# A change to a kernel

A Trainium2 kernel in raw Bass. Each change is traced through the code before it is run; then its result is given, and at the end why.

## The inputs

From the reference program:

~~~python
kernel_name = 'mk_sandwich_d1_jaxref_r8_5a1ea3'
~~~

The reference program's inputs, by name, type and shape:

~~~text
L0_attn_x: float32 [8, 512, 128]
L0_attn_ln_gamma: float32 [128]
L0_attn_ln_beta: float32 [128]
L0_attn_w_qkv: float32 [128, 3072]
L0_attn_w_out: float32 [1024, 128]
L0_ffn_centroids: float32 [8, 128]
L0_ffn_ln_g: float32 [8, 128]
L0_ffn_ln_b: float32 [8, 128]
L0_ffn_w1: float32 [8, 512, 128]
L0_ffn_b1: float32 [8, 512]
L0_ffn_w2: float32 [8, 128, 512]
L0_ffn_b2: float32 [8, 128]
~~~

## The kernel

This version passes the check below. Parts that the changes do not touch are left out, as marked.

~~~python
from contextlib import ExitStack
import numpy as np
import concourse.bass as bass
from concourse import mybir
F32 = mybir.dt.float32
F32R = mybir.dt.float32r
I32 = mybir.dt.int32
U32 = mybir.dt.uint32
ALU = mybir.AluOpType
ACT = mybir.ActivationFunctionType
AX = mybir.AxisListType
B, N, D = 8, 512, 128
H, DH = 16, 64
E, F = 8, 512
P = 128
EPS = 1e-5
SCALE = DH ** -0.5
NP = H // 2
PAIRS = B * NP
KT = N // P
TILES = B * KT
HALF = DH // 2
WC = 2 * P
FC = F // P
AHEAD = 5
BEHIND = 5
# ... lines 27 to 32 left out
def sandwich_program(nc, x, wqk, wv, wo, rope, gb, cent_t, eg, eb, w1t, b1, w2t, b2, out):
# ... lines 34 to 37 left out
    with ctx:
        def sem(name):
            return ctx.enter_context(nc.semaphore(name))
        def keep(name, shape, dt=F32):
            return ctx.enter_context(nc.sbuf_tensor(name, shape, dt))
# ... lines 43 to 46 left out
        nothing = keep("nothing", [P, D])
# ... lines 48 to 71 left out
        def at(name, shape, dt=F32):
            return attn.enter_context(nc.sbuf_tensor(name, shape, dt))
        probs = at("probs", [P, 2, 2, KT, N])
        psums = at("psums", [P, 2, 2, N])
# ... lines 76 to 78 left out
        wqk_all = at("wqk_all", [P, NP, 2 * WC], F32R)
        wqk_st = at("wqk_st", [P, 2, 2 * WC], F32R)
        wv_st = at("wv_st", [P, 2, 2 * DH])
        wo_st = at("wo_st", [P, 2, D])
        xt_st = at("xt_st", [P, N])
        kk = at("kk", [P, 2, 2, 2, N], F32R)
        qq = at("qq", [P, 2, 2, 2, N], F32R)
        vals = at("vals", [P, 2, KT, 2 * DH])
        rope_c = at("rope_c", [P, 2, N])
        rope_s = at("rope_s", [P, 2, N])
        rope_w = at("rope_w", [P, 2, N])
        roped = at("roped", [P, 2, N])
        cs = at("cs", [P, 3, N])
        mxp = at("mxp", [P, P])
# ... lines 93 to 96 left out
        rden = at("rden", [P, N])
        onorm = at("onorm", [P, N])
        xraw = at("xraw", [P, D])
# ... lines 100 to 107 stand in the diff
            return ffn.enter_context(nc.sbuf_tensor(name, shape, dt))
        b1s = ff("b1s", [P, E, F])
        b2s = ff("b2s", [P, E, D])
        cmp = ff("cmp", [P, E, TILES])
# ... lines 112 to 130 left out
        bank = [ctx.enter_context(nc.psum_tensor(f"bank{i}", [P, 512], F32)) for i in range(4)]
        st_ps = ctx.enter_context(nc.psum_tensor("st_ps", [P, 2, N], F32))
        mx_ps = ctx.enter_context(nc.psum_tensor("mx_ps", [P, 2, N], F32))
# ... lines 134 to 140 stand in the diff
        s_gc = sem("s_gc")
        s_clear = sem("s_clear")
        s_ew = sem("s_ew")
# ... lines 144 to 146 left out
        p_rstd = sem("p_rstd")
        p_g = sem("p_g")
        p_tr = sem("p_tr")
# ... lines 150 to 159 stand in the diff
        hi_done = sem("hi_done")
        lo_done = sem("lo_done")
        v_read = sem("v_read")
        max_mm = sem("max_mm")
        max_read = sem("max_read")
# ... lines 165 to 167 left out
        exp_done = sem("exp_done")
        av_done = sem("av_done")
        o_copied = sem("o_copied")
        pool_sum = sem("pool_sum")
# ... lines 172 to 180 left out
        out_read = sem("out_read")
# ... lines 182 to 194 left out
        q_route = sem("q_route")
# ... lines 196 to 223 left out
        def ge(eng, s, v):
            if isinstance(v, int) and v <= 0:
                return
            eng.wait_ge(s, v)
        def pairs(eng, body):
            body(0, True, False)
            body(1, True, False)
            with eng.Fori(2, BEHIND) as m:
                body(m, True, False)
# ... lines 233 to 241 stand in the diff
            def one(t, u):
                step(t, u % NB, lambda d: not isinstance(t, int) or 0 <= t + d < SLOTS)
            end = (SLOTS - NB) // NB
            for t in range(-3, NB + 1):
                one(t, t % NB)
            with eng.Fori(1, end) as m:
# ... lines 248 to 251 left out
        def turn(t, u):
            return t // NB if isinstance(t, int) else (t - u) // NB
# ... lines 254 to 257 left out
        def _(sp):
            def load_x(T):
                ge(sp, p_v, 4 * T - 2)
                src = x_t[T] if isinstance(T, int) else x_t[bass.ds(T, 1)].rearrange("o p d -> p (o d)")
                sp.dma_start(xraw[:, :], src).then_inc(x_in, 16)
# ... lines 263 to 288 stand in the diff
                sp.wait_ge(rope_read, 4 * j + 4)
                for q in range(4):
                    to, fr = q * HALF, (q ^ 1) * HALF
                    sp.dma_start(rope_w[to:to + HALF, :, :], rope_s[fr:fr + HALF, :, :]).then_inc(swap_in, 16)
            def den_spread(n):
                sp.wait_ge(den_copied, n + 1)
                for h in range(2):
                    sp.dma_start(den_row[h:h + 1, :], den_sb[h * DH:h * DH + 1, :]).then_inc(den_out, 16)
                sp.wait_ge(den_out, 32 * (n + 1))
                sp.dma_start(den8[:, :], den_row.rearrange("h (p c) -> (h p) c", c=8)).then_inc(den8_in, 16)
            def rden_spread(n):
# ... lines 300 to 303 left out
                for h in range(2):
                    sp.dma_start(rden[h * DH:(h + 1) * DH, :], rden_row[h:h + 1, :].to_broadcast([DH, N])).then_inc(rden_in, 16)
            def load_q(Q):
# ... lines 307 to 343 stand in the diff
            sp.wait_ge(q_scat, 16 * (TILES - BEHIND))
            for k in range(BEHIND):
                sp.dma_start(pay[:, k, X1:X1 + D], x_t[TILES - BEHIND + k]).then_inc(q_in, 16)
            rden_spread(PAIRS - 1)
            sp.wait_ge(out_read, PAIRS)
# ... lines 349 to 353 left out
            sp.wait_ge(q_scat, 16 * TILES)
# ... lines 355 to 371 left out
        def _(pool):
            g = nc.gpsimd
            order = [0]
            def link(ins):
                order[0] += 1
                ins.then_inc(s_gc, 1)
# ... lines 378 to 399 left out
            def rstd(src, dst, stat, own, done, i):
                pool.wait_ge(stat, i + 1)
                g.tensor_tensor(dst, src, eps[:, :], ALU.add).then_inc(own, 1)
# ... lines 403 to 406 left out
            def q_rs(Q, i, k=0):
                rstd(stats[:, k, 7:8], rstd_q[:, k, 0:1], q_stat, q_g, q_rstd, Q * 3 + i)
            def low_x(T):
                pool.wait_ge(p_hi, T + 1)
                at_ = bass.ds(T % RING * P, P)
# ... lines 412 to 446 stand in the diff
                ge(pool, out_mm, n)
                g.tensor_tensor(onorm[:, :], osb[:, r, :], rden[:, :], ALU.mult).then_inc(o_norm, 1)
            def scatter(k=0):
                g.indirect_dma_start(out=rows, out_offset=bass.IndirectOffsetOnAxis(ap=pos[:, k:k + 1], axis=0),
                                     in_=pay[:, k, :], in_offset=None).then_inc(q_scat, 16)
            def body(m, prep, post):
                first = isinstance(m, int) and m == 0
                last = isinstance(m, int) and m == TILES - 1
# ... lines 455 to 462 stand in the diff
                        q_rs(Q, 0)
# ... lines 464 to 482 stand in the diff
            for i in range(3):
                for k in range(BEHIND):
                    pool.wait_ge(q_stat, 3 * (TILES - BEHIND) + i * BEHIND + k + 1)
                    g.tensor_tensor(rstd_q[:, k, 0:1], stats[:, k, 7:8], eps[:, :], ALU.add).then_inc(q_g, 1)
                    pool.wait_ge(q_g, 3 * (TILES - BEHIND) + i * BEHIND + k + 1)
                    g.tensor_tensor(rstd_q[:, k, 0:1], rstd_q[:, k, 0:1], minus_half[:, :], ALU.pow).then_inc(q_rstd, 1)
            for k in range(BEHIND):
                pool.wait_ge(q_route, TILES - BEHIND + k + 1)
                scatter(k)
            pool.wait_ge(out_read, PAIRS)
# ... lines 493 to 500 left out
            def step(t, u, on):
# ... lines 502 to 504 left out
                if on(-1):
                    w = (u - 1) % NB
                    pool.wait_ge(f_stat, t)
                    g.tensor_tensor(frs[:, w, 0:1], fst[:, w, 7:8], eps[:, :], ALU.add).then_inc(f_g, 1)
# ... lines 509 to 515 left out
                if on(-2):
                    w = (u - 2) % NB
                    pool.wait_ge(f_norm, t - 1)
                    g.tensor_tensor(ores[:, w, :], yrow[:, w, :], rest_in[:, w, X1 - XS:X1 - XS + D], ALU.add)\
                     .then_inc(f_res, 1)
            slots(pool, step)
        @block.scalar
# ... lines 523 to 542 stand in the diff
                act.wait_ge(av_done, n + 1)
                ge(act, o_norm, n - 1)
                a.activation(osb[:, r, :], o_ps[:, :], ACT.Copy).then_inc(o_copied, 1)
            def copy_den(n):
                act.wait_ge(den_mm, n + 1)
# ... lines 548 to 561 stand in the diff
                        ins = a.activation(kk[half, r, c, h, :], roped[half, 1, :], ACT.Copy)
                    ins.then_inc(hi_done, 1)
            def exps(n, r, kt):
                for h in range(2):
# ... lines 566 to 572 stand in the diff
                a.activation(rt[:, k, 1:2], rt[:, k, 0:1], ACT.Exp, scale=-1.0).then_inc(q_ea, 1)
            def body(m, prep, post):
                first = isinstance(m, int) and m == 0
                last = isinstance(m, int) and m == TILES - 1
                for r in range(2):
                    n = 2 * m + r
# ... lines 579 to 602 stand in the diff
            for k in range(BEHIND):
                exp_alpha(TILES - BEHIND + k, k)
            def step(t, u, on):
# ... lines 606 to 611 left out
        def _(dve):
# ... lines 613 to 628 left out
            def p_mean():
                aggregate(pst, p_stat)
            def p_third(T):
# ... lines 632 to 640 stand in the diff
                v.memset(kk[DH:P, r, 1, 0, :].bitcast(F32), 0.0)
                v.memset(kk[0:DH, r, 1, 1, :].bitcast(F32), 0.0).then_inc(s_clear, 1)
            v.memset(acc[:, :, :], 0.0).then_inc(s_clear, 1)
            dve.wait_ge(s_clear, 3)
            for r in range(2):
                v.memset(kk[DH:DH + KT, r, 1, 0, :].bitcast(F32), 1.0)
                v.memset(kk[0:KT, r, 1, 1, :].bitcast(F32), 1.0).then_inc(s_clear, 1)
            dve.wait_ge(s_const, 32)
            dve.wait_ge(s_gconst, 1)
            for T in range(AHEAD):
                p_first(T)
                p_stats(T, 0)
                p_mean()
                p_second(T)
# ... lines 655 to 664 stand in the diff
                v.tensor_tensor(rope_c[:, t, :], ps[:, :], cs[:, 0, :], ALU.mult).then_inc(rope_read, 1)
            def lay_max(j, r):
                dve.wait_ge(t_done, j + 1)
                ge(dve, st_mm, 8 * (j - 1))
                for h, half in ((0, slice(DH, P)), (1, slice(0, DH))):
                    v.tensor_tensor(qq[half, r, 1, h, :].rearrange("p (k n) -> p k n", k=KT),
                                    aux_ps[half, 0:P].rearrange("p (o n) -> p o n", o=1).to_broadcast([DH, KT, P]),
                                    cs[half, 2, :].rearrange("p (k n) -> p k n", k=KT), ALU.mult)\
                     .then_inc(mask_done, 1)
            def low_parts(j, r):
                dve.wait_ge(hi_done, 6 * j + 4)
                ge(dve, st_mm, 8 * (j - 1))
                for h in range(2):
                    half = slice(h * DH, (h + 1) * DH)
                    v.tensor_tensor(qq[half, r, 1, h, :], roped[half, 0, :], qq[half, r, 0, h, :].bitcast(F32),
                                    ALU.subtract).then_inc(lo_done, 1)
                dve.wait_ge(hi_done, 6 * j + 6)
                for h in range(2):
                    half = slice(h * DH, (h + 1) * DH)
# ... lines 684 to 695 stand in the diff
                v.reciprocal(rden8[:, :], den8[:, :]).then_inc(den_recip, 1)
            def add_out(n, b):
                dve.wait_ge(out_mm, n + 1)
                ge(dve, out_read, n)
                here = acc[:, :, :].rearrange("p t d -> p (t d)")[:, bass.ds(b % 2 * N, N)]
                v.tensor_tensor(here, here, scr1[:, :], ALU.add).then_inc(out_read, 1)
            def q_tile(Q, k, at_, num):
# ... lines 703 to 705 left out
                here = acc[:, :, :].rearrange("p t d -> p (t d)")[:, bass.ds(Q % RING * D, D)]
                def mine(i, ins):
                    ins.then_inc(q_v, 1)
# ... lines 709 to 713 left out
                def a0(added):
                    dve.wait_ge(out_read, added)
                    ge(dve, q_scat, 16 * Q if k == 0 else 16 * (TILES - BEHIND))
                    stat(here, st, q_v)
                def a1():
                    dve.wait_ge(q_rstd, num(0) + 1)
                    mine(2, v.tensor_scalar(tm, here, st[:, 6:7], rs, ALU.subtract, ALU.mult))
                    dve.wait_ge(q_in, 16 * (Q + 1) if k == 0 and not isinstance(Q, int) or k == 0 and Q < TILES - BEHIND else 16 * TILES)
                    v.tensor_tensor(xa, xa, tm, ALU.add).then_inc(q_v, 1)
# ... lines 723 to 725 left out
                def a2():
# ... lines 727 to 729 left out
                    dve.wait_ge(q_xs, Q + 1)
# ... lines 731 to 737 left out
                def expert(c, ready):
                    dve.wait_ge(q_aff, ready)
                    af = aux_ps[:, c:c + E]
                    v.tensor_reduce(rt[:, k, 0:1], af, AX.X, ALU.max).then_inc(q_mx, 1)
                    dve.wait_ge(q_mx, Q + 1)
# ... lines 743 to 746 left out
                def place(c, ready):
                    dve.wait_ge(q_ea, Q + 1)
# ... lines 749 to 754 left out
                    v.tensor_tensor(base[:, :], base[:, :], aux_ps[:, c + E:c + 2 * E], ALU.add)
                    v.tensor_scalar(token[:, :], token[:, :], float(P), None, ALU.add)
                    mine(14, v.tensor_tensor(ra[:, k, 1, :], ra[:, k, 0, :], oh[:, k, :], ALU.mult))
                    mine(15, v.tensor_reduce(rt[:, k, 4:5], ra[:, k, 1, :], AX.X, ALU.add))
                    v.tensor_copy(pos[:, k:k + 1], rt[:, k, 4:5]).then_inc(q_route, 1)
                return a0, a1, a2, a3, copy_xs, expert, place, stats_of, mean
            def body(m, prep, post):
                first = isinstance(m, int) and m == 0
                last = isinstance(m, int) and m == TILES - 1
                T, Q = m + AHEAD, m - BEHIND
                if post:
                    a0, a1, a2, a3, copy_xs, expert, place, stats_of, mean = q_tile(
                        Q, 0, lambda i: Q * Q_STEPS + i, lambda i: Q * 3 + i)
                n, r = 2 * m, 0
                def both(i, between):
                    if prep and i < 2:
                        p_stats(T, i)
                    if post:
                        stats_of(i)
                    between()
                    if prep and i < 2:
# ... lines 776 to 836 stand in the diff
            add_out(PAIRS - 1, B - 1)
            done = TILES - BEHIND
            tiles = [q_tile(done + k, k, lambda i, k=k: done * Q_STEPS + AT[i][k], lambda i, k=k: done * 3 + i * BEHIND + k)
                     for k in range(BEHIND)]
            AT, count = {}, 0
            for part_ in ((1,), (2, 3, 4, 5), (6,), (7,), (8, 9, 10), (11, 12, 13, 14, 15)):
                for k in range(BEHIND):
# ... lines 844 to 846 left out
            for i in range(3):
                for t in tiles:
                    t[i](PAIRS) if i == 0 else t[i]()
# ... lines 850 to 861 left out
            def link(ins):
                steps[0] += 1
                ins.then_inc(r_v, 1)
# ... lines 865 to 869 left out
            dve.wait_ge(q_route, TILES)
# ... lines 871 to 896 left out
            v.tensor_scalar(fpos[:, :], base[:, :], part[:, 0:1], None, ALU.add).then_inc(s_route, 1)
# ... lines 898 to 901 left out
            def step(t, u, on):
# ... lines 903 to 907 left out
                if on(-1):
# ... lines 909 to 911 left out
                    def mine(i, ins):
                        ins.then_inc(f_v, 1)
# ... lines 914 to 923 left out
                    v.scalar_tensor_tensor(out=y, in0=rest_in[:, w, 0:D], scalar=rest_in[:, w, REST - XS:REST - XS + 1],
                                           in1=y, op0=ALU.mult, op1=ALU.add).then_inc(f_v, 1)
# ... lines 926 to 935 left out
                if on(2):
                    w = (u + 2) % NB
                    v.tensor_scalar(xte[:, w, :], bank[w][:, 0:P], egb[:, 0, bass.ds(e, 1)],
                                    egb[:, 1, bass.ds(e, 1)], ALU.mult, ALU.add).then_inc(fxt[w], 1)
# ... lines 940 to 942 left out
                if on(1):
# ... lines 944 to 946 left out
                    v.tensor_tensor(hrow[:, w, :], bank[w][:, :], b1s[:, bass.ds(e, 1), :].rearrange("p o f -> p (o f)"),
                                    ALU.add).then_inc(fhb[w], 1)
            slots(dve, step)
        @block.tensor
        def _(pe):
            t_ = nc.tensor
            def p_turn(T):
                pe.wait_ge(p_v, 4 * T + 4)
                t_.transpose(aux_ps[:, 0:P], xn[:, 1, :], ident[:, :]).then_inc(p_tr, 1)
            pe.wait_ge(s_gconst, 1)
            for T in range(AHEAD):
                ge(pe, p_xt, T)
                p_turn(T)
            def qk_cols(r, part_, kind):
                c0 = part_ * WC + kind * P
                return wqk_st[:, r, c0:c0 + P]
            def project(r, b, kind):
                ps = (scr0, scr1)[kind]
                cols = bass.ds(b % 2 * N, N)
# ... lines 966 to 999 stand in the diff
                if kt == 0:
                    pe.wait_ge(mask_done, 2 * n + 2)
                for h in range(2):
                    ge(pe, exp_done, 8 * n + 2 * kt + h - 1)
                    ks = slice(kt * P, (kt + 1) * P)
                    t_.matmul(st_ps[:, h, :], kk[:, r, 0, h, ks], qq[:, r, 0, h, :], start=True, stop=False)
                    t_.matmul(st_ps[:, h, :], kk[:, r, 1, h, ks], qq[:, r, 1, h, :], start=False, stop=True)\
                      .then_inc(st_mm, 1)
            def weigh(n, r, kt):
                if kt == 0:
                    pe.wait_ge(v_read, n + 1)
                    ge(pe, o_copied, n)
                pe.wait_ge(exp_done, 8 * n + 2 * kt + 2)
                for h in range(2):
                    ins = t_.matmul(o_ps[h * DH:(h + 1) * DH, :], vals[:, r, kt, h * DH:(h + 1) * DH],
                                    probs[:, r, h, kt, :], start=(kt == 0), stop=(kt == KT - 1))
                if kt == KT - 1:
# ... lines 1017 to 1023 stand in the diff
            def project_out(n, half, r, reads):
                pe.wait_ge(o_norm, n + 1)
                pe.wait_ge(wo_in[r], 16 * (half + 1))
                pe.wait_ge(rope_read, reads)
                ge(pe, out_read, n)
                for k in range(KT):
                    ins = t_.matmul(scr1[:, k * P:(k + 1) * P], onorm[:, k * P:(k + 1) * P], wo_st[:, r, :],
                                    start=True, stop=True)
                ins.then_inc(out_mm, 1)
            def q_turn(Q, k=0):
                pe.wait_ge(q_xs, Q + 1)
                t_.transpose(aux_ps[:, 0:P], pay[:, k, XS:XS + D], ident[:, :]).then_inc(q_xst, 1)
            def q_affinity(Q, k=0, c=0):
                pe.wait_ge(q_xsc, Q + 1)
                t_.matmul(aux_ps[:, c:c + E], xst[:, k, :], cts[:, :], start=True, stop=True).then_inc(q_aff, 1)
            def q_ranks(Q):
                pe.wait_ge(q_oh, Q + 1)
                t_.matmul(aux_ps[:, 0:E], upper[:, :], oh[:, 0, :], start=True, stop=True)
                t_.matmul(aux_ps[:, E:2 * E], ones[:, :], oh[:, 0, :], start=True, stop=True).then_inc(q_rank, 1)
            def body(m, prep, post):
                first = isinstance(m, int) and m == 0
                last = isinstance(m, int) and m == TILES - 1
                T, Q = m + AHEAD, m - BEHIND
# ... lines 1047 to 1103 stand in the diff
            denominators(end, 1, 2 * PAIRS)
            project_out(end - 1, TILES - 1, 0, 4 * PAIRS)
            project_out(end, TILES - 1, 1, 4 * PAIRS)
            pe.wait_ge(den_copied, PAIRS)
            done = TILES - BEHIND
            for k in range(BEHIND):
                ge(pe, q_xsc, done + k)
                q_turn(done + k, k)
            pe.wait_ge(q_xsc, TILES)
            for k in range(BEHIND):
                q_affinity(done + k, k, k * 2 * E)
            pe.wait_ge(q_oh, TILES)
            for k in range(BEHIND):
                t_.matmul(aux_ps[:, k * 2 * E:k * 2 * E + E], upper[:, :], oh[:, k, :], start=True, stop=True)
                t_.matmul(aux_ps[:, k * 2 * E + E:(k + 1) * 2 * E], ones[:, :], oh[:, k, :], start=True, stop=True)\
# ... lines 1119 to 1123 left out
            def step(t, u, on):
                if on(2):
# ... lines 1126 to 1128 left out
                    t_.transpose(bank[w][:, 0:P], xh_in[:, w, :], ident[:, :]).then_inc(ft[w], 1)
# ... lines 1130 to 1135 left out
                if on(0):
                    pe.wait_ge(fhb[u], turn(t, u) + 1)
                    for c in range(FC):
                        ins = t_.transpose(bank[u][:, c * P:(c + 1) * P], hrow[:, u, c * P:(c + 1) * P], ident[:, :])
                    ins.then_inc(fht[u], 1)
                if on(-1):
# ... lines 1142 to 1145 left out
                    for c in range(FC):
                        ins = t_.matmul(z_ps[w], hcol[:, w, c, :],
                                        w2s[:, bass.ds(e, 1), c, :].rearrange("p o d -> p (o d)"), start=(c == 0), stop=(c == FC - 1))
                    ins.then_inc(fz[w], 1)
# ... lines 1150 to 1188 left out
~~~

## The check

Each version is built for the chip and then run in the instruction-level simulator with its race detector on. The run must end, and the outputs must be finite and agree with the reference within bounds. A version can fail by a data race, a semaphore race, a deadlock, NaN or inf, wrong values, a read of memory that it has not written, or a refusal by the build. The simulator fills memory that was never written with NaN and refuses most reads of bytes that still belong to an earlier tile.

## Change 1, to the kernel above

~~~diff
--- before.py
+++ after.py
@@ -100,8 +100,7 @@
         xn = at("xn", [P, 2, D])
         pst = at("pst", [P, 8])
         prs = at("prs", [P, 2])
-        w_land = psums[:, :].rearrange("p r h n -> p (r h) n")
-        LAND = 4
+        w_land = psums[:, :].rearrange("p r h (a n) -> p (r h a) n", n=WC)
         attn.close()
         ffn = ExitStack()
         def ff(name, shape, dt=F32):
@@ -134,7 +133,7 @@
         scr0, scr1, o_ps, aux_ps = bank
         z_ps = [ps[:, h, 0:D] for ps in (mx_ps, st_ps) for h in range(2)]
         s_const = sem("s_const")
-        s_w = [sem(f"s_w{i}") for i in range(LAND)]
+        s_w = [sem(f"s_w{i}") for i in range(NP)]
         s_whi = sem("s_whi")
         s_wlo = sem("s_wlo")
         s_gconst = sem("s_gconst")
@@ -150,10 +149,12 @@
         p_xt = sem("p_xt")
         p_hi = sem("p_hi")
         p_lo = sem("p_lo")
-        stage_in = [sem("stage_in0"), sem("stage_in1")]
+        qk_in = [sem("qk_in0"), sem("qk_in1")]
+        wv_in = [sem("wv_in0"), sem("wv_in1")]
         xt_in = sem("xt_in")
         wo_in = [sem("wo_in0"), sem("wo_in1")]
-        pe_proj = sem("pe_proj")
+        qk_proj = sem("qk_proj")
+        v_proj = sem("v_proj")
         rope_read = sem("rope_read")
         swap_in = sem("swap_in")
         rope_added = sem("rope_added")
@@ -233,9 +234,12 @@
             body(BEHIND, True, True)
             with eng.Fori(BEHIND + 1, TILES - AHEAD) as m:
                 body(m, True, True)
-            with eng.Fori(TILES - AHEAD, TILES - 1) as m:
+            with eng.Fori(TILES - AHEAD, TILES - 2) as m:
                 body(m, False, True)
+            body(TILES - 2, False, True)
             body(TILES - 1, False, True)
+        def m_is(m, value):
+            return isinstance(m, int) and m == value
         def batch(m):
             return m // KT
         def slots(eng, step):
@@ -263,26 +267,21 @@
             load_x(0)
             sp.dma_start(cs[:, :, :], rope.rearrange("c p n -> p c n")).then_inc(s_const, 16)
             sp.dma_start(gbs[:, :], gb).then_inc(s_const, 16)
-            for p in range(LAND):
-                sp.dma_start(w_land[:, p, 0:WC], wqk[p]).then_inc(s_w[p], 16)
+            for p in range(NP):
+                sp.dma_start(w_land[:, p, :], wqk[p]).then_inc(s_w[p], 16)
             for T in range(1, AHEAD):
                 load_x(T)
-            for p in range(LAND, NP):
-                sp.wait_ge(s_whi, p - LAND + 1)
-                sp.wait_ge(s_wlo, p - LAND + 1)
-                sp.dma_start(w_land[:, p - LAND, 0:WC], wqk[p]).then_inc(s_w[p - LAND], 16)
-            sp.wait_ge(s_whi, NP)
-            sp.wait_ge(s_wlo, NP)
-            def stage(j, r, p, early):
-                if not early:
-                    sp.wait_ge(pe_proj, 3 * j - 3)
-                sp.dma_start(wqk_st[:, r, :].bitcast(F32), wqk_all[:, p, :].bitcast(F32)).then_inc(stage_in[r], 16)
-                sp.dma_start(wv_st[:, r, :], wv[p]).then_inc(stage_in[r], 16)
+            def stage_qk(j, r, p):
+                ge(sp, qk_proj, 2 * j - 2)
+                sp.dma_start(wqk_st[:, r, :].bitcast(F32), wqk_all[:, p, :].bitcast(F32)).then_inc(qk_in[r], 16)
+            def stage_v(j, r, p):
+                ge(sp, v_proj, j - 1)
+                sp.dma_start(wv_st[:, r, :], wv[p]).then_inc(wv_in[r], 16)
             def stage_out(j, r, p):
                 ge(sp, out_mm, j - 1)
                 sp.dma_start(wo_st[:, r, :], wo[p]).then_inc(wo_in[r], 16)
             def stage_x(m):
-                ge(sp, pe_proj, 6 * m)
+                ge(sp, v_proj, 2 * m)
                 sp.wait_ge(p_xt, KT * batch(m) + KT)
                 sp.dma_start(xt_st[:, :], xt[:, bass.ds(batch(m) % 2 * N, N)]).then_inc(xt_in, 16)
             def swap(j):
@@ -307,37 +306,50 @@
                 ge(sp, q_scat, 16 * Q)
                 sp.dma_start(pay[:, 0, X1:X1 + D], x_t[bass.ds(Q, 1)].rearrange("o p d -> p (o d)")).then_inc(q_in, 16)
             def body(m, prep, post):
+                first = isinstance(m, int) and m == 0
+                last = isinstance(m, int) and m == TILES - 1
+                half = NP // 2
                 for r in range(2):
                     n = 2 * m + r
-                    first = isinstance(m, int) and m == 0
-                    last = isinstance(m, int) and m == TILES - 1
                     if not r and prep:
                         load_x(m + AHEAD)
                     if not r and post:
                         load_q(m - BEHIND)
-                    if not (last and r):
-                        swap(n + 1)
+                    if not last:
+                        swap(n + 2)
                     if not (first and not r):
                         den_spread(n - 1)
-                    if not last:
-                        if not r:
-                            stage_x(m + 1)
-                        stage(n + 2, r, (m + 1) % (NP // 2) * 2 + r, False)
+                    if r and not last:
+                        stage_x(m + 1)
+                    if not (isinstance(m, int) and m >= TILES - 2):
+                        stage_qk(n + 4, r, (m + 2) % half * 2 + r)
                     if not first:
-                        half = m + r - 1
-                        stage_out(n - 1, 1 - r, half % (NP // 2) * 2 + 1 - r)
+                        stage_out(n - 1, 1 - r, (m + r - 1) % half * 2 + 1 - r)
+                    if not (last or m_is(m, TILES - 2) and r):
+                        stage_v(n + 3, 1 - r, (m + 1 + r) % half * 2 + 1 - r)
                     if not (first and not r):
                         rden_spread(n - 1)
             for n in (0, 1):
-                stage(n, n, n, True)
+                sp.wait_ge(s_whi, n + 1)
+                sp.wait_ge(s_wlo, n + 1)
+                stage_qk(n, n, n)
+            stage_x(0)
+            for n in (0, 1):
+                stage_v(n, n, n)
                 stage_out(n, n, n)
-            stage_x(0)
+            swap(0)
+            for n in (2, 3):
+                sp.wait_ge(s_whi, NP)
+                sp.wait_ge(s_wlo, NP)
+                stage_qk(n, n - 2, n)
+                if n == 2:
+                    swap(1)
+                    stage_v(2, 0, 2)
             sp.dma_start(w1s[:, :, :], w1t.rearrange("e d f -> d e f")).then_inc(s_ew, 16)
             sp.dma_start(w2s[:, :, :, :], w2t.rearrange("e (c p) d -> p e c d", p=P)).then_inc(s_ew, 16)
             sp.dma_start(egb[:, 0, :], eg).then_inc(s_ew, 16)
             sp.dma_start(egb[:, 1, :], eb).then_inc(s_ew, 16)
             sp.dma_start(cts[:, :], cent_t).then_inc(s_ew, 16)
-            swap(0)
             pairs(sp, body)
             den_spread(PAIRS - 1)
             stage_out(PAIRS - 1, 1, NP - 1)
@@ -412,35 +424,31 @@
                 g.tensor_tensor(xt_lo[:, at_], xt[:, at_], xt_hi[:, at_].bitcast(F32), ALU.subtract).then_inc(p_lo, 1)
             def low_weights(p):
                 pool.wait_ge(s_whi, p + 1)
-                g.tensor_tensor(wqk_all[:, p, WC:2 * WC], w_land[:, p % LAND, 0:WC], wqk_all[:, p, 0:WC].bitcast(F32),
+                g.tensor_tensor(wqk_all[:, p, WC:2 * WC], w_land[:, p, :], wqk_all[:, p, 0:WC].bitcast(F32),
                                 ALU.subtract).then_inc(s_wlo, 1)
             for T in range(AHEAD):
                 p_rs(T, 0)
                 p_rs(T, 1)
                 low_x(T)
-                if T < LAND:
+                if T < 2:
                     low_weights(T)
-            for p in range(LAND, NP):
+            for p in range(2, NP):
                 low_weights(p)
             def add_rope(j):
                 pool.wait_ge(swap_in, 64 * (j + 1))
-                for t in range(2):
-                    ge(pool, hi_done, 6 * (j - 1) + 4 + 2 * t)
-                    ge(pool, lo_done, 4 * (j - 1) + 2 + 2 * t)
-                    g.tensor_tensor(roped[:, t, :], rope_c[:, t, :], rope_w[:, t, :], ALU.add)\
-                     .then_inc(rope_added, 1)
+                ge(pool, hi_done, 6 * j)
+                ge(pool, lo_done, 4 * j)
+                g.tensor_tensor(roped[:, :, :], rope_c[:, :, :], rope_w[:, :, :], ALU.add).then_inc(rope_added, 1)
             def add_probs(n, r, kt, routed=None):
                 if kt == 1:
                     ge(pool, den_mm, n - 1)
-                for h in range(2):
-                    if h and routed is not None:
-                        pool.wait_ge(q_route, routed)
-                    pool.wait_ge(exp_done, 8 * n + 2 * kt + h + 1)
-                    if kt > 1:
-                        pool.wait_ge(pool_sum, 6 * n + 2 * (kt - 2) + h + 1)
-                    first = probs[:, r, h, 0, :] if kt == 1 else psums[:, r, h, :]
-                    g.tensor_tensor(psums[:, r, h, :], first, probs[:, r, h, kt, :], ALU.add)\
-                     .then_inc(pool_sum, 1)
+                else:
+                    pool.wait_ge(pool_sum, 3 * n + kt - 1)
+                if routed is not None:
+                    pool.wait_ge(q_route, routed)
+                pool.wait_ge(exp_done, 8 * n + 2 * kt + 2)
+                first = probs[:, r, :, 0, :] if kt == 1 else psums[:, r, :, :]
+                g.tensor_tensor(psums[:, r, :, :], first, probs[:, r, :, kt, :], ALU.add).then_inc(pool_sum, 1)
             def normalise(n, r):
                 pool.wait_ge(rden_in, 32 * (n + 1))
                 pool.wait_ge(o_copied, n + 1)
@@ -455,8 +463,6 @@
                 T, Q = m + AHEAD, m - BEHIND
                 for r in range(2):
                     n = 2 * m + r
-                    if not (last and r):
-                        add_rope(n + 1)
                     if not r and prep:
                         p_rs(T, 0)
                     if not r and post:
@@ -464,19 +470,22 @@
                     if not first:
                         normalise(n - 2, r)
                     add_probs(n, r, 1)
-                    if r and prep:
-                        low_x(T)
-                    add_probs(n, r, 2)
                     if not r and post:
                         q_rs(Q, 1)
                     if not r and prep:
                         p_rs(T, 1)
-                    add_probs(n, r, 3, Q + 1 if r and post else None)
+                    if not last:
+                        add_rope(n + 2)
+                    add_probs(n, r, 2)
+                    if r and prep:
+                        low_x(T)
                     if not r and post:
                         q_rs(Q, 2)
+                    add_probs(n, r, 3, Q + 1 if r and post else None)
                     if r and post:
                         scatter()
             add_rope(0)
+            add_rope(1)
             pairs(pool, body)
             normalise(PAIRS - 2, 0)
             normalise(PAIRS - 1, 1)
@@ -523,20 +532,20 @@
         def _(act):
             a = nc.scalar
             def high_weights(p):
-                act.wait_ge(s_w[p % LAND], 16 * (p // LAND + 1))
-                a.activation(wqk_all[:, p, 0:WC], w_land[:, p % LAND, 0:WC], ACT.Copy).then_inc(s_whi, 1)
+                act.wait_ge(s_w[p], 16)
+                a.activation(wqk_all[:, p, 0:WC], w_land[:, p, :], ACT.Copy).then_inc(s_whi, 1)
             def high_x(T):
                 act.wait_ge(p_xt, T + 1)
                 at_ = bass.ds(T % RING * P, P)
                 a.activation(xt_hi[:, at_], xt[:, at_], ACT.Copy).then_inc(p_hi, 1)
             for T in range(AHEAD):
-                if T < LAND:
+                if T < 2:
                     high_weights(T)
                 high_x(T)
-            for p in range(LAND, NP):
+            for p in range(2, NP):
                 high_weights(p)
             def copy_v(j, r):
-                act.wait_ge(pe_proj, 3 * j + 3)
+                act.wait_ge(v_proj, j + 1)
                 ge(act, av_done, j - 1)
                 a.activation(vals[:, r].rearrange("p k d -> p (k d)"), scr0[:, :], ACT.Copy).then_inc(v_read, 1)
             def copy_o(n, r):
@@ -548,14 +557,13 @@
                 ge(act, den_out, 32 * n)
                 a.activation(den_sb[:, :], aux_ps[:, :], ACT.Copy).then_inc(den_copied, 1)
             def split_q(j, r):
-                act.wait_ge(rope_added, 2 * j + 1)
+                act.wait_ge(rope_added, j + 1)
                 ge(act, st_mm, 8 * (j - 1))
                 for h in range(2):
                     src = roped[h * DH:(h + 1) * DH, 0, :]
                     a.activation(qq[0:DH, r, 0, h, :], src, ACT.Copy).then_inc(hi_done, 1)
                     a.activation(qq[DH:P, r, 0, h, :], src, ACT.Copy).then_inc(hi_done, 1)
             def split_k(j, r):
-                act.wait_ge(rope_added, 2 * j + 2)
                 for h in range(2):
                     half = slice(h * DH, (h + 1) * DH)
                     for c in range(2):
@@ -566,7 +574,7 @@
                     act.wait_ge(st_mm, 8 * n + 2 * kt + h + 1)
                     if kt == 0 and h == 0:
                         ge(act, av_done, n - 1)
-                        ge(act, pool_sum, 6 * (n - 1))
+                        ge(act, pool_sum, 3 * (n - 1))
                     a.activation(probs[:, r, h, kt, :], st_ps[:, h, :], ACT.Exp, scale=SCALE).then_inc(exp_done, 1)
             def exp_alpha(Q, k=0):
                 act.wait_ge(q_mx, Q + 1)
@@ -579,24 +587,26 @@
                     more = not (last and r)
                     if not (first and not r):
                         copy_o(n - 1, 1 - r)
+                    exps(n, r, 0)
+                    if not (first and not r):
                         copy_den(n - 1)
+                    exps(n, r, 1)
                     if more:
                         copy_v(n + 1, 1 - r)
-                    exps(n, r, 0)
-                    if more:
-                        split_q(n + 1, 1 - r)
-                    exps(n, r, 1)
-                    if more:
-                        split_k(n + 1, 1 - r)
                     if r and prep:
                         high_x(m + AHEAD)
                     exps(n, r, 2)
                     exps(n, r, 3)
+                    if not last:
+                        split_q(n + 2, r)
+                        split_k(n + 2, r)
                     if r and post:
                         exp_alpha(m - BEHIND)
             split_q(0, 0)
             split_k(0, 0)
             copy_v(0, 0)
+            split_q(1, 1)
+            split_k(1, 1)
             pairs(act, body)
             copy_o(PAIRS - 1, 1)
             copy_den(PAIRS - 1)
@@ -632,9 +642,11 @@
                 dve.wait_ge(p_rstd, 2 * T + 2)
                 ge(dve, p_tr, T)
                 v.tensor_scalar(xn[:, 1, :], xn[:, 0, :], pst[:, 6:7], prs[:, 1:2], ALU.subtract, ALU.mult).then_inc(p_v, 1)
-            def p_fourth(T, projected):
+            def p_fourth(T, m):
                 dve.wait_ge(p_tr, T + 1)
-                ge(dve, pe_proj, projected)
+                if m is not None:
+                    dve.wait_ge(qk_proj, 4 * m + 4)
+                    dve.wait_ge(xt_in, 16 * (m + 1))
                 v.tensor_scalar(xt[:, bass.ds(T % RING * P, P)], aux_ps[:, 0:P], gbs[:, 0:1], gbs[:, 1:2],
                                 ALU.mult, ALU.add).then_inc(p_xt, 1)
             for r in range(2):
@@ -655,10 +667,10 @@
                 p_stats(T, 1)
                 p_mean()
                 p_third(T)
-                p_fourth(T, 0)
+                p_fourth(T, None)
             def rope_products(j, t):
-                dve.wait_ge(pe_proj, 3 * j + t + 1)
-                ge(dve, rope_added, 2 * j - 1 + t)
+                dve.wait_ge(qk_proj, 2 * j + t + 1)
+                ge(dve, rope_added, j)
                 ge(dve, swap_in, 64 * j)
                 ps = (scr0, scr1)[t]
                 v.tensor_tensor(rope_s[:, t, :], ps[:, :], cs[:, 1, :], ALU.mult).then_inc(rope_read, 1)
@@ -684,12 +696,12 @@
                     under = slice((1 - h) * DH, (2 - h) * DH)
                     v.tensor_tensor(kk[under, r, 0, h, :], roped[half, 1, :], kk[half, r, 0, h, :].bitcast(F32),
                                     ALU.subtract).then_inc(lo_done, 1)
-            def maxima(j, qt):
-                if qt == 0:
+            def maxima(j, i):
+                if i == 0:
                     ge(dve, t_done, j)
-                dve.wait_ge(max_mm, 4 * j + qt + 1)
-                v.tensor_reduce(mxp[:, :].rearrange("p (h c) -> p h c", h=2)[:, :, qt],
-                                mx_ps[:, :, :], AX.X, ALU.max).then_inc(max_read, 1)
+                dve.wait_ge(max_mm, 8 * j + i + 1)
+                column = i % 2 * DH + i // 2
+                v.tensor_reduce(mxp[:, column:column + 1], mx_ps[:, i % 2, :], AX.X, ALU.max).then_inc(max_read, 1)
             def recip(n):
                 dve.wait_ge(den8_in, 16 * (n + 1))
                 ge(dve, rden_out, 16 * n)
@@ -776,61 +788,76 @@
                         p_mean()
                     if post:
                         mean()
-                rope_products(n + 1, 0)
-                rope_products(n + 1, 1)
                 lay_max(n, r)
+                if not last:
+                    rope_products(n + 2, 0)
+                    rope_products(n + 2, 1)
+                maxima(n + 1, 0)
+                maxima(n + 1, 1)
                 if not first:
                     recip(n - 1)
                 if prep:
                     p_first(T)
                 if post:
                     a0(2 * m - 2)
-                both(0, lambda: low_parts(n + 1, 1 - r))
+                both(0, lambda: maxima(n + 1, 2))
+                maxima(n + 1, 3)
                 if post:
                     a1()
                 if prep:
                     p_second(T)
-                both(1, lambda: maxima(n + 1, 0))
-                maxima(n + 1, 1)
+                both(1, lambda: maxima(n + 1, 4))
+                maxima(n + 1, 5)
                 if post:
                     a2()
                 if prep:
                     p_third(T)
-                both(2, lambda: maxima(n + 1, 2))
+                both(2, lambda: maxima(n + 1, 6))
                 if not first:
                     add_out(n - 2, batch(m - 1))
-                maxima(n + 1, 3)
+                maxima(n + 1, 7)
+                if not last:
+                    low_parts(n + 2, r)
                 if post:
                     a3()
                 n, r = 2 * m + 1, 1
+                lay_max(n, r)
                 if not last:
-                    rope_products(n + 1, 0)
-                    rope_products(n + 1, 1)
-                lay_max(n, r)
+                    rope_products(n + 2, 0)
+                    rope_products(n + 2, 1)
+                    maxima(n + 1, 0)
+                    maxima(n + 1, 1)
+                recip(n - 1)
                 if prep:
-                    p_fourth(T, 3 * n + 3)
+                    p_fourth(T, m)
+                if not last:
+                    maxima(n + 1, 2)
                 if post:
                     copy_xs(Q + 1)
-                recip(n - 1)
                 if not last:
-                    low_parts(n + 1, 1 - r)
-                    maxima(n + 1, 0)
+                    maxima(n + 1, 3)
+                    maxima(n + 1, 4)
                 if post:
                     expert(0, Q + 1)
                 if not last:
-                    maxima(n + 1, 1)
+                    maxima(n + 1, 5)
                 if not first:
                     add_out(n - 2, batch(m - 1))
+                if not last:
+                    maxima(n + 1, 6)
                 if post:
                     place(0, Q + 1)
                 if not last:
-                    maxima(n + 1, 2)
-                    maxima(n + 1, 3)
+                    maxima(n + 1, 7)
+                    low_parts(n + 2, r)
             rope_products(0, 0)
             rope_products(0, 1)
             low_parts(0, 0)
-            for qt in range(KT):
-                maxima(0, qt)
+            rope_products(1, 0)
+            rope_products(1, 1)
+            for i in range(2 * KT):
+                maxima(0, i)
+            low_parts(1, 1)
             pairs(dve, body)
             recip(PAIRS - 1)
             add_out(PAIRS - 2, B - 1)
@@ -966,34 +993,36 @@
                 t_.matmul(ps[:, :], qk_cols(r, 1, kind), xt_hi[:, cols], start=True, stop=False)
                 t_.matmul(ps[:, :], qk_cols(r, 0, kind), xt_lo[:, cols], start=False, stop=False)
                 t_.matmul(ps[:, :], qk_cols(r, 0, kind), xt_hi[:, cols], start=False, stop=True)\
-                  .then_inc(pe_proj, 1)
+                  .then_inc(qk_proj, 1)
             def project_q(j, half, r, b):
-                pe.wait_ge(stage_in[r], 32 * (half + 1))
+                pe.wait_ge(qk_in[r], 16 * (half + 1))
                 pe.wait_ge(p_lo, KT * b + KT)
-                ge(pe, v_read, j)
+                ge(pe, v_read, j - 1)
+                ge(pe, rope_read, 4 * j - 2)
                 project(r, b, 0)
             def project_k(j, r, b):
-                ge(pe, out_read, j - 3)
+                ge(pe, out_read, j - 4)
                 ge(pe, rope_read, 4 * j)
                 project(r, b, 1)
-            def project_v(j, half, r):
-                pe.wait_ge(rope_read, 4 * j + 2)
-                pe.wait_ge(xt_in, 16 * (half + 1))
+            def project_v(j, half, r, reads, staged):
+                pe.wait_ge(rope_read, reads)
+                ge(pe, v_read, j)
+                pe.wait_ge(wv_in[r], 16 * (half + 1))
+                pe.wait_ge(xt_in, 16 * staged)
                 for k in range(KT):
                     ins = t_.matmul(scr0[:, k * P:(k + 1) * P], xt_st[:, k * P:(k + 1) * P], wv_st[:, r, :],
                                     start=True, stop=True)
-                ins.then_inc(pe_proj, 1)
-            def max_scores(j, r, qt):
-                if qt == 0:
+                ins.then_inc(v_proj, 1)
+            def max_scores(j, r, i):
+                if i == 0:
                     pe.wait_ge(hi_done, 6 * j + 6)
                     pe.wait_ge(lo_done, 4 * j + 4)
-                ge(pe, max_read, 4 * j + qt)
-                for place_, h in ((0, 1), (1, 0)):
-                    ins = t_.matmul(mx_ps[:, place_, :], qq[:, r, 0, h, qt * P:(qt + 1) * P], kk[:, r, 0, h, :],
-                                    start=True, stop=True)
-                ins.then_inc(max_mm, 1)
+                ge(pe, max_read, 8 * j + i - 1)
+                qt, h = i // 2, 1 - i % 2
+                t_.matmul(mx_ps[:, i % 2, :], qq[:, r, 0, h, qt * P:(qt + 1) * P], kk[:, r, 0, h, :],
+                          start=True, stop=True).then_inc(max_mm, 1)
             def turn_max(j):
-                pe.wait_ge(max_read, 4 * j + 4)
+                pe.wait_ge(max_read, 8 * j + 8)
                 ge(pe, den_copied, j - 1)
                 t_.transpose(aux_ps[:, 0:P], mxp[:, :], ident[:, :]).then_inc(t_done, 1)
             def scores(n, r, kt):
@@ -1017,7 +1046,7 @@
                     ins.then_inc(av_done, 1)
             def denominators(n, r, laid):
                 pe.wait_ge(mask_done, laid)
-                pe.wait_ge(pool_sum, 6 * n + 6)
+                pe.wait_ge(pool_sum, 3 * n + 3)
                 for h in range(2):
                     ins = t_.matmul(aux_ps[h * DH:(h + 1) * DH, :], ones[:, 0:DH], psums[:, r, h, :], start=True, stop=True)
                 ins.then_inc(den_mm, 1)
@@ -1047,57 +1076,60 @@
                 for r in range(2):
                     n = 2 * m + r
                     more = not (last and r)
-                    if more:
-                        project_q(n + 1, m + r, 1 - r, batch(m + r))
-                    if not r and post:
-                        ge(pe, q_route, Q)
+                    def maxi(*which_):
+                        if more:
+                            for i in which_:
+                                max_scores(n + 1, 1 - r, i)
                     if not r and not first:
-                        ge(pe, p_xt, T if prep else TILES)
+                        if post and not m_is(m, BEHIND):
+                            pe.wait_ge(q_route, Q)
+                        pe.wait_ge(p_xt, T if prep else TILES)
                     turn_max(n)
-                    if more:
-                        project_k(n + 1, 1 - r, batch(m + r))
+                    if not last:
+                        project_q(n + 2, m + 1, r, batch(m + 1))
+                        project_k(n + 2, r, batch(m + 1))
+                    maxi(0, 1)
+                    scores(n, r, 0)
                     if not (first and not r):
                         denominators(n - 1, 1 - r, 2 * n + 2)
-                    if more:
-                        project_v(n + 1, m + r, 1 - r)
-                    scores(n, r, 0)
+                    maxi(2)
+                    scores(n, r, 1)
                     if r and prep:
                         pe.wait_ge(den_copied, n)
                         p_turn(T)
-                    scores(n, r, 1)
                     weigh(n, r, 0)
+                    maxi(3)
                     if r and post:
                         pe.wait_ge(den_copied, n)
                         if prep:
                             pe.wait_ge(p_xt, T + 1)
                         q_turn(Q)
+                    if more:
+                        project_v(n + 1, m + r, 1 - r, PAIRS * 4 if last else 4 * n + 10, m + r + 1)
                     scores(n, r, 2)
                     weigh(n, r, 1)
-                    scores(n, r, 3)
+                    maxi(4)
                     if r and post:
                         q_affinity(Q)
+                    scores(n, r, 3)
                     weigh(n, r, 2)
-                    if more:
-                        max_scores(n + 1, 1 - r, 0)
-                    if not r and not first:
-                        project_out(n - 2, m - 1, r, 4 * n + 8)
+                    maxi(5)
+                    if not first:
+                        project_out(n - 2, m - 1, r, PAIRS * 4 if last else 4 * n + 12)
+                    maxi(6)
                     weigh(n, r, 3)
-                    if more:
-                        max_scores(n + 1, 1 - r, 1)
                     if r and post:
                         q_ranks(Q)
-                    if r and not first:
-                        project_out(n - 2, m - 1, r, 4 * n + 8 if more else 4 * PAIRS)
-                    if more:
-                        max_scores(n + 1, 1 - r, 2)
-                        max_scores(n + 1, 1 - r, 3)
+                    maxi(7)
             dve_ready = 5
             pe.wait_ge(s_clear, dve_ready)
             project_q(0, 0, 0, 0)
             project_k(0, 0, 0)
-            project_v(0, 0, 0)
-            for qt in range(KT):
-                max_scores(0, 0, qt)
+            project_q(1, 0, 1, 0)
+            project_k(1, 1, 0)
+            project_v(0, 0, 0, 6, 1)
+            for i in range(2 * KT):
+                max_scores(0, 0, i)
             pairs(pe, body)
             end = PAIRS - 1
             pe.wait_ge(q_route, TILES - BEHIND)
~~~

### Trace

1. Hunks, in the diff's order.
- `w_land` becomes 8 slots of 256 floats over `psums`, and `LAND` goes.
- `s_w` grows to 8. `stage_in` splits into `qk_in` and `wv_in`, and `pe_proj` into `qk_proj` and `v_proj`.
- `pairs` peels m = 30.
- SP: `stage_qk`, `stage_v`, `stage_x`, the swap one pair further ahead, a new prologue.
- Pool: `low_weights`, a single `add_rope`, two-head `add_probs`, a new order.
- ACT: split moved to n+2 at the body's end, `copy_den` and `copy_v` moved.
- DVE: `p_fourth` waits, `rope_products` waits, `maxima` per head (8 per pair, one `mx_ps` bank each), a new order.
- PE: projections of n+2, `project_v` of n+1, `max_scores` per bank, a new order.

2. `w_land`. `psums` has 2·2·512 = 2048 floats per partition, so 8·256 fits exactly. The first overwrite is `add_probs(0,0,1)` on Pool. Pool has by then passed `s_whi` 8 inside `low_weights(7)`, so ACT has finished reading, and Pool's own reads precede it with the `add_rope` waits between. `wqk_all` is filled before `stage_qk(0)` and `stage_qk(1)` by `s_whi`/`s_wlo` n+1, and before the others by NP. Closed.

3. Prologue deadlock? PE runs q0, k0, q1, k1, v0. q1 needs `rope_read` 2, k1 needs 4, v0 needs 6. DVE runs rope 0 (gives 4), `low_parts(0)`, then rope 1, which needs `rope_added` 1 and `swap_in` 64. SP issues `swap(0)` after `rope_read` 4 and before waiting for `s_whi` 8. Pool then runs `add_rope(0)` and ACT `split_q(0)`. ACT's `copy_v(0)` waits for v0, which needs `rope_products(1,0)`. `swap(1)` needs `rope_read` 8, `stage_v(2)` needs `v_proj` 1, `stage_qk(3)` needs `qk_proj` 4; all are reached. `add_rope(1)` needs `hi_done` 6 and `lo_done` 4, from pair 0. No cycle.

4. Bank `scr0` holds q(j), v(j-1), q(j+1), v(j). `project_q(j)` waits `v_read` j-1 (copies 0..j-2) and `rope_read` 4j-2 (q(j-1) read). `project_v(n+1)` waits 4n+10 = 4(n+2)+2, so q(n+2) is read, and `v_read` n+1. At n=62 it waits 256, the total. Closed on both sides.

5. Bank `scr1` holds k(n+2), then out(n-2). `project_k(j)` waits `out_read` j-4. At body n that is n-2, covering outs 0..n-3, the last one issued before it. `project_out(n-2)` waits 4n+12 = 4(n+3), so k(n+2) is read. For m=31 it is 256. Closed.

6. Are the two `mx_ps` banks safe now that they alternate? Score i waits `max_read` 8j+i-1, which means index i-2, the former user of bank i%2, is read. For i=0 this is 8j-1, pair j-1's index 6; for i=1, index 7. The old mapping put h=1 in place 0 and each place's maximum in column place·64+qt; `h = 1 - i % 2` and `column = i % 2 * DH + i // 2` keep it. `mxp` is rewritten only after `t_done` j. Closed.

7. Rope buffers. `rope_products(j)` waits `rope_added` j and `swap_in` 64j, so `rope_c`, `rope_s` and `rope_w` of j-1 are free. `add_rope(j)` waits `hi_done` 6j and `lo_done` 4j, so `roped` is free. `split_q(n+2)` reuses slot r of `qq` (`split_k(n+2)` that of `kk`). It waits `st_mm` 8(n+1), all scores of pair n. `split_k` follows on ACT's queue behind the same waits. Closed.

8. Staging. `stage_qk(n+4)` waits `qk_proj` 2n+6, projections 0..n+2, the former user of slot r. `project_q(n+2)` waits 16(m+2), the (m+2)th load of that slot; weight index (m+2)%4·2+r matches. `stage_v(n+3)` waits `v_proj` n+2, covering v(n+1) of the same slot. `project_v(n+1, m+r)` waits `wv_in` 16(m+r+1). Last loads: qk 63 at m=29, v 63 at m=30, r=0. `stage_x(m+1)` waits `v_proj` 2m+2. No two loads on one of these semaphores are in flight at once, so the partial increments of which the Trainium skill's DMA page warns cannot mix.

9. `wo_st` slot 1 has one load more than its uses: pair 1 is loaded in the prologue and again at m=1. `project_out(3,1,1)` waits only 32 and could be met by the repeat. The Trainium skill's DMA page says queue order does not order completions, so this wait alone does not show that the load has landed. It stands in the kernel that passes with identical calls and counts. In both versions `stage_out(n-1)` is issued before `rden_spread(n-1)`, on which the use depends. The change does not alter that relation.

10. The xt ring. The ring's size is left out; 8 tiles fit `% 2 * N`. At m=3, `p_fourth(8)` overwrites tile 0. It waits `qk_proj` 16, so pairs 0..7 (batch 0) are projected, and `xt_in` 64, so the x stages of m=0..3 have landed. Pairs 8 and 9, projected in that same body, use batch 1. They need `p_lo` 8, whose T=7 comes from body 2. `high_x` follows `p_xt`. Closed.

11. `aux_ps`. `turn_max(n)` waits `den_copied` n-1, and at r=0 also `q_route` Q and `p_xt` T. At m=5 the omitted wait is for zero. `denominators(n-1)` waits `mask_done` 2n+2, so `lay_max` has read. `p_turn` waits `den_copied` n; `q_turn` waits that and `p_xt` T+1. Closed.

12. `add_probs` gives 3 per pair. kt=2 waits 3n+1, kt=3 waits 3n+2, `exp_done` is 8n+2kt+2, the denominators wait 3n+3, ACT waits 3(n-1) for pair n-2. The kt=1 wait `den_mm` n-1 frees slot r. The operands are SBUF only, legal on Pool.

13. Deadlock in a middle body, r=0. DVE: `recip(n-1)` needs ACT's `copy_den` after `exps(n,0)`, and PE issues scores 0 and the denominators after only maxima scores 0 and 1, which DVE reads first. `both(0)` gives Pool its statistics and needs score 2. `a1` needs `q_rs(Q,0)`, before `add_probs`. `both(1)` needs score 4, before scores 3 on PE. `p_third` needs `p_rs(T,1)`, ahead of `add_rope`. `low_parts(n+2)` needs the split after `exps(n,3)`, which needs `add_rope(n+2)`, whose swap is early on SP. No cycle.

14. Same body, r=1. `p_fourth` needs `p_turn`, issued after scores 1. `copy_xs` needs `q_turn`, before `project_v`. `project_v` needs `stage_x(m+1)`, behind only the swap and `den_spread`. `expert` needs `q_affinity`, after score 4, and DVE takes maximum 4 first. `place` needs `exp_alpha`, after the split of n+2, whose `add_rope` precedes Pool's `q_route` wait. `q_ranks` comes before score 7, and DVE reads maximum 7 after `place`. The orders agree.

15. The last body. At m=31 DVE skips rope and `low_parts`, PE skips the projections, r=0 still handles maxima and v of pair 63, and r=1 skips them. ACT, Pool and SP's `swap` use the same conditions. Seven more semaphores are asked for; the full total cannot be formed from the printed lines, but the names visible stay below the 256 on the core, of which some are reserved.

16. Weighing: no fault is opened by the change. The riskiest new access is `project_v` writing `scr0` after the further-ahead q(n+2), closed by `pe.wait_ge(rope_read, reads)` with 4n+10. The residual risks are the inherited `wo_in` count and left-out lines. The forecast is a pass.

Verdict before the run: it passes the check (chance of passing: 85 in 100).

### Result

The version passed the check.

## Why change 1 passed

A near version failed with a data race:

~~~text
PsumBankConflict: PSUM bank conflict (core 0): Activation READ(bank0) and the earlier PE WRITE(bank0) both use PSUM bank 0, partitions 0-31, and nothing orders them: the earlier instruction is PE instruction #18 and engine Activation is only synchronized with PE instructions through #15.
Prior Instruction I-6500 :  PE Matmult out=[dt.float32@bank0_set:[[512, 128], [1, 512]]] in=[dt.float32r@xt_hi_set:[[1024, 128], [1, 512]], dt.float32r@wqk_st_set+512:[[1024, 128], [1, 128]]] start_tensor_calc=False stop_tensor_calc=True tile_size=(128, 128) tile_position=(0, 0)  update:S[qk_proj]++1
[cut]
~~~

From that version to this one:

~~~diff
--- before.py
+++ after.py
@@ -344,6 +344,6 @@
                 stage_qk(n, n - 2, n)
                 if n == 2:
+                    swap(1)
                     stage_v(2, 0, 2)
-                    swap(1)
             sp.dma_start(w1s[:, :, :], w1t.rearrange("e d f -> d e f")).then_inc(s_ew, 16)
             sp.dma_start(w2s[:, :, :, :], w2t.rearrange("e (c p) d -> p e c d", p=P)).then_inc(s_ew, 16)
@@ -851,11 +851,12 @@
                     maxima(n + 1, 7)
                     low_parts(n + 2, r)
-            for n in range(2):
-                rope_products(n, 0)
-                rope_products(n, 1)
-                low_parts(n, n)
-                if n == 0:
-                    for i in range(2 * KT):
-                        maxima(0, i)
+            rope_products(0, 0)
+            rope_products(0, 1)
+            low_parts(0, 0)
+            rope_products(1, 0)
+            rope_products(1, 1)
+            for i in range(2 * KT):
+                maxima(0, i)
+            low_parts(1, 1)
             pairs(dve, body)
             recip(PAIRS - 1)
@@ -1125,7 +1126,7 @@
             project_q(0, 0, 0, 0)
             project_k(0, 0, 0)
-            project_v(0, 0, 0, 2, 1)
             project_q(1, 0, 1, 0)
             project_k(1, 1, 0)
+            project_v(0, 0, 0, 6, 1)
             for i in range(2 * KT):
                 max_scores(0, 0, i)
~~~

Bank `scr0` (bank 0) is shared by the q and v projections, and it is easiest to break in the prologue. For the copies of v, `project_q(j)` now waits only `ge(pe, v_read, j - 1)`, so `project_q(1, 0, 1, 0)` does not wait for any copy of v. That is sound only while no v has yet been written.

The passing version keeps this by issuing q(1) before v(0). `project_v(0, 0, 0, 6, 1)` waits for `rope_read` 6: four from pair 0 and two from `rope_products(1, 0)`, so DVE has finished reading q(1). The next writer, q(2), waits for `v_read` 1.

The near version issued v(0) with a count of 2, then q(1). `copy_v(0, 0)` waits for `v_proj` 1, and q(1) could overwrite the bank while ACT read it. The message fits: the earlier write updates `qk_proj`, reads `wqk_st_set+512` (slot 1, kind 0), and is PE #18, while Activation is synchronized through #15, which leaves the three matmuls of q(1).

The DVE order must change too: `maxima(0, i)` ahead of rope 1 would wait on scores queued behind v(0), which waits on rope 1 (not run). The deciding rule, that two engines on one bank and quadrant need an order, comes from the message and the Trainium skill's PSUM page.

The trace in hindsight. The forecast was right. Step 4 decided it, with the order q(j), v(j-1), q(j+1) and both waits; step 3 gives `rope_read` 6 for v0, which is what orders the prologue. The recount agrees: 4n+10, 4n+12, 8j+i-1, 2n+6, and seven added semaphores (four, two and one). The semaphore total in step 15 rested on left-out lines, as did the ring size in step 10; the pass settles these for the build and the simulator. Step 9's `wo_in` count of 32 is correct, and the passing version has that count; the pass settles nothing about it on a chip.

To carry over. When a projection is moved a pair ahead and its wait on the other user of a shared PSUM bank is relaxed by one, list the bank's writers and readers in queue order, prologue included, and check that each new write waits for the last read.
